# A change to a kernel

A Trainium2 kernel in Tile for eight cores. Each change is traced through the code before it is run; then its result is given, and at the end why.

## The inputs

From the reference program:

~~~python
kernel_name = 'mk_adaln_d2_jaxref_r8_0a9a56'
~~~

The reference program's inputs, by name, type and shape, before any split over the cores:

~~~text
L0_attn_x: bfloat16 [4, 512, 128]
L0_attn_Wqkv: bfloat16 [384, 128]
L0_attn_Wout: bfloat16 [128, 128]
L0_attn_bout: bfloat16 [128]
L0_ffn_rms_w: bfloat16 [128]
L0_ffn_gate_w: bfloat16 [8, 128]
L0_ffn_W1: bfloat16 [8, 128, 512]
L0_ffn_b1: bfloat16 [8, 512]
L0_ffn_W2: bfloat16 [8, 512, 128]
L0_ffn_b2: bfloat16 [8, 128]
L0_c: bfloat16 [4, 128]
L0_wmod: bfloat16 [128, 768]
L1_attn_past_states: bfloat16 [2, 1, 256, 128]
L1_attn_Wq: bfloat16 [128, 128]
L1_attn_bq: bfloat16 [128]
L1_attn_Wk: bfloat16 [128, 128]
L1_attn_bk: bfloat16 [128]
L1_attn_Wv: bfloat16 [128, 128]
L1_attn_bv: bfloat16 [128]
L1_attn_Wo: bfloat16 [128, 128]
L1_attn_bo: bfloat16 [128]
L1_attn_Wrq: bfloat16 [128, 128]
L1_attn_brq: bfloat16 [128]
L1_attn_Wrk: bfloat16 [128, 128]
L1_attn_brk: bfloat16 [128]
L1_attn_Wrv: bfloat16 [128, 128]
L1_attn_brv: bfloat16 [128]
L1_attn_Wg: bfloat16 [256, 128]
L1_attn_bg: bfloat16 [128]
L1_ffn_Wg: bfloat16 [128, 8]
L1_ffn_W1: bfloat16 [8, 128, 512]
L1_ffn_W3: bfloat16 [8, 128, 512]
L1_ffn_W2: bfloat16 [8, 512, 128]
L1_c: bfloat16 [4, 128]
L1_wmod: bfloat16 [128, 768]
~~~

## The kernel

This version passes the check below.

~~~python
import contextlib
import numpy as np
import concourse.bass as bass
import concourse.tile as tile
from concourse import mybir
from concourse.libnrt import (
    PhysicalAddress,
    get_dma_mask_from_physical,
    logical_to_physical_core_id,
)
F32 = mybir.dt.float32
BF = mybir.dt.bfloat16
FH = mybir.dt.float16
ALU = mybir.AluOpType
ACTF = mybir.ActivationFunctionType
AX = mybir.AxisListType
SCALE = 8.0 ** -0.5
NEG = -1.0e30
def input_shard_spec():
    b = ("core_a", "core_b")
    return {
        "L0_attn_x": (b, None, None),
        "L0_c": (b, None),
        "L1_c": (b, None),
    }
def _tables():
    cols = {}
    parts = []
    off = 0
    def add(name, a):
        nonlocal off
        a = np.asarray(a, np.float32)
        cols[name] = (off, a.shape[1])
        parts.append(a)
        off += a.shape[1]
    p = np.arange(128)
    r = p % 32
    add("ident", np.eye(128))
    add("sgq", -1.0 * ((r >= 8) & (r < 16))[:, None])
    sk = -1.0 * ((r >= 16) & (r < 24))
    add("sgk", (sk + (r == 24) + (r == 25))[:, None])
    add("hm", np.stack([p // 32 == j for j in range(4)], 1))
    add("aug", np.stack([r == 24, r == 25], 1))
    add("e0", np.broadcast_to(p[:, None] == 0, (128, 128)))
    add("iota8", np.broadcast_to(np.arange(8), (128, 8)))
    mk = np.zeros((2, 128, 64), np.float32)
    mq = np.zeros((2, 128, 256), np.float32)
    for c in range(2):
        a = np.arange(64)
        mk[c] = np.where(p[:, None] <= 2 * a[None] + c, 0.0, NEG)
        mq[c] = np.where(np.arange(256)[None] <= 2 * p[:, None] + c, 0.0, NEG)
    common = np.concatenate(parts, 1)
    return common, cols, np.concatenate([mk, mq], 2)
class Ordered:
    def __init__(self, tc, eng):
        self.tc, self.eng, self.after = tc, eng, None
    def __getattr__(self, name):
        f = getattr(self.eng, name)
        def call(*a, **k):
            r = f(*a, **k)
            if self.after is not None and hasattr(r, "ins"):
                info = mybir.DependencyInfo(mybir.DependencyClass.NoSync, mybir.DependencyReason.DATA)
                self.tc.add_manual_dep(r.ins, self.after.ins.name, info, reason="issue order")
            return r
        return call
def kernel(tc, ins, outs):
    nc = tc.nc
    out = outs[0]
    G = nc.gpsimd
    V, S, T = Ordered(tc, nc.vector), Ordered(tc, nc.scalar), Ordered(tc, nc.tensor)
    common, cols, percore = _tables()
    groups = [list(range(8))]
    NCOM = common.shape[1]
    com_d = nc.inline_tensor(common, name="com_tab")
    per_d = nc.inline_tensor(percore, name="per_tab")
    pid = nc.partition_id()
    par = pid % 2
    st = contextlib.ExitStack()
    with st:
        wp = st.enter_context(tc.sbuf_pool(name="w", bufs=1))
        sp = st.enter_context(tc.sbuf_pool(name="s", bufs=2))
        pmx = st.enter_context(tc.psum_pool(name="pmx", bufs=3))
        pex = st.enter_context(tc.psum_pool(name="pex", bufs=2))
        po = st.enter_context(tc.psum_pool(name="po", bufs=1))
        pm = st.enter_context(tc.psum_pool(name="pm", bufs=2))
        def bmx():
            return pmx.tile([128, 512], F32, name="mx")
        def bex():
            return pex.tile([128, 512], F32, name="ex")
        def misc(dt=F32):
            return pm.tile([128, 512 if dt == F32 else 1024], dt, name="misc")
        x0 = ins["L0_attn_x"]
        SY = nc.sync
        def load(name, shape, ap, eng=None, dt=BF):
            t = wp.tile(shape, dt, name=name)
            (eng or SY).dma_start(out=t[:], in_=ap)
            return t
        def col(name, v, eng=None):
            return load(name, [128, 1], v.rearrange("(d o) -> d o", o=1), eng)
        xf = load("xf", [128, 4, 128], x0[0].rearrange("(t p) d -> p t d", p=128))
        com = load("com", [128, NCOM], com_d[:, :], S, F32)
        c0 = load("c0", [128, 1], ins["L0_c"].rearrange("o k -> k o"))
        wqkv = load("wqkv", [128, 3, 128], ins["L0_attn_Wqkv"].rearrange("(s e) d -> e s d", s=3), S)
        wmod0 = load("wmod0", [128, 768], ins["L0_wmod"][:, :])
        per = load("per", [128, 320], per_d[bass.ds(par, 1)].rearrange("o p f -> (o p) f"), G, F32)
        xo = load("xo", [128, 2, 128], x0[0].rearrange("(b a c) d -> a c b d", c=2, b=2)[:, bass.ds(par, 1)].rearrange("a c b d -> a (c b) d"), G)
        wout = load("wout", [128, 128], ins["L0_attn_Wout"][:, :])
        gatew = load("gatew", [8, 128], ins["L0_ffn_gate_w"][:, :])
        bout_bc = load("bout_bc", [128, 128], ins["L0_attn_bout"].rearrange("(o d) -> o d", o=1).to_broadcast([128, 128]))
        rmsw = col("rmsw", ins["L0_ffn_rms_w"])
        past = load("past", [128, 4, 128], ins["L1_attn_past_states"].rearrange("q b (t p) d -> p (q b t) d", p=128))
        wl = {}
        c1 = load("c1", [128, 1], ins["L1_c"].rearrange("o k -> k o"))
        wmod1 = load("wmod1", [128, 768], ins["L1_wmod"][:, :])
        for n in ("Wrk", "Wrv", "Wq", "Wk", "Wv", "Wo", "Wrq"):
            wl[n] = load("l1" + n, [128, 128], ins["L1_attn_" + n][:, :])
        wg2 = load("wg2", [128, 2, 128], ins["L1_attn_Wg"].rearrange("(s d) e -> d s e", s=2))
        bl = {}
        for n in ("bv", "bo", "brv", "bg"):
            bl[n] = col("l1" + n, ins["L1_attn_" + n])
        wgate1 = load("wgate1", [128, 8], ins["L1_ffn_Wg"][:, :])
        b1p = wp.tile([128, 512], BF, name="b1p")
        b2p = wp.tile([128, 1024], BF, name="b2p")
        biasq = wp.tile([128, 2, 512], BF, name="biasq")
        mpl_s, mpl_r, mpad = [], [], []
        for blk in range(2):
            a = wp.tile([128, 4, 4, 32], FH, name=f"mpls{blk}")
            V.memset(a[:], 0.0)
            mpl_s.append(a)
            a = wp.tile([128, 4, 4, 32], FH, name=f"mplr{blk}")
            V.memset(a[:], 0.0)
            mpl_r.append(a)
            a = wp.tile([128, 128], FH, name=f"mpad{blk}")
            V.memset(a[:], 0.0)
            mpad.append(a)
        pts = [wp.tile([128, 512], FH, name=f"pt{i}") for i in range(8)]
        pt_n = [0]
        def next_pt(kind):
            pt_n[0] += 1
            return pts[pt_n[0] % 4 + 4 * kind] if kind < 2 else pts[pt_n[0] % 8]
        va0 = wp.tile([128, 4, 16, 17], FH, name="va0")
        var = wp.tile([128, 4, 16, 17], FH, name="var")
        va1 = wp.tile([128, 4, 16, 17], FH, name="va1")
        for a in (va0, var, va1):
            V.memset(a[:, :, :, 16:17], 1.0)
        V.memset(b1p[:], 0.0)
        mh = wp.tile([128, 8], F32, name="mh")
        G.memset(mh[:], -0.5)
        kz0 = wp.tile([128, 16, 512], FH, name="kz0")
        kzr = wp.tile([128, 16, 512], FH, name="kzr")
        for i in range(4):
            G.memset(kz0[:, 4 * i:4 * i + 4].rearrange("p a b -> p (a b)").bitcast(F32), 0.0)
        zero = wp.tile([128, 1], F32, name="zero")
        V.memset(zero[:], 0.0)
        for i, t in enumerate(pts):
            if i < 4:
                V.memset(t[:].rearrange("p (a k) -> p a k", a=2)[:, :, 0:64], 0.0)
            else:
                V.memset(t[:, 0:64], 0.0)
        w1 = load("w1", [128, 8, 512], ins["L0_ffn_W1"].rearrange("e d f -> d e f"))
        w2 = load("w2", [128, 8, 4, 128], ins["L0_ffn_W2"].rearrange("e (f c) d -> f e c d", c=4))
        SY.dma_start(out=b1p[0:8, :], in_=ins["L0_ffn_b1"][:, :])
        f1 = load("f1", [128, 8, 512], ins["L1_ffn_W1"].rearrange("e d f -> d e f"))
        def tab(name):
            o, n = cols[name]
            return com[:, o:o + n]
        hT1 = wp.tile([128, 2, 2, 128], FH, name="hT1")
        hTp = wp.tile([128, 2, 2, 128], FH, name="hTp")
        every = wp.tile([128, 2, 8, 128], BF, name="every")
        S.activation(every[:].rearrange("p k r d -> p (k r d)").bitcast(F32), com[:, 0:1].to_broadcast([128, 1024]), ACTF.Copy, scale=0.0)
        cc = st.enter_context(tc.collective(replica_groups=groups, shared_outs=[hTp[:], every[:]], sems=4))
        sem_x = cc.sems[0:2]
        sem_g = cc.sems[2:4]
        idf = tab("ident")
        idb = wp.tile([128, 128], BF, name="idb")
        V.tensor_copy(idb[:], idf)
        sgq, sgk, aug, iota8, hm = tab("sgq"), tab("sgk"), tab("aug"), tab("iota8"), tab("hm")
        acopy = lambda o, i: S.activation(o, i, ACTF.Copy)
        idh = wp.tile([128, 128], FH, name="idh")
        acopy(idh[:], idf)
        hmb = wp.tile([128, 4, 128], FH, name="hmb")
        acopy(hmb[:], hm.unsqueeze(2).to_broadcast([128, 4, 128]))
        mkb = wp.tile([128, 64], BF, name="mkb")
        mqb = wp.tile([128, 256], BF, name="mqb")
        e0 = wp.tile([128, 128], BF, name="e0")
        mark = {}
        def rstd(ms_ap, n, eps, nm):
            r = sp.tile([128, n], F32, name=f"r{n}{nm}")
            v = sp.tile([128, n], F32, name=f"v{n}{nm}")
            mark["eps"] = V.tensor_scalar(v[:], ms_ap, eps, None, ALU.add)
            G.tensor_tensor(r[:], v[:], mh[:, 0:n], ALU.pow)
            return r
        def stats(aps, nm):
            n = len(aps)
            bs = sp.tile([128, n, 6], F32, name=f"bs{n}{nm}")
            mv = sp.tile([128, n, 2], F32, name=f"mv{n}{nm}")
            for i, a in enumerate(aps):
                V.bn_stats(bs[:, i], a)
                V.bn_aggr(mv[:, i], bs[:, i])
            return mv
        def lnorm(dst_list, aps, nm):
            mv = stats(aps, nm)
            r = rstd(mv[:, :, 1], len(aps), 1e-5, nm)
            if nm == "a":
                G.tensor_scalar(one[:], r[:, 0:1], 0.0, 1.0, ALU.mult, ALU.add)
            for i, a in enumerate(aps):
                mark["z"] = V.tensor_scalar(dst_list[i], a, mv[:, i, 0:1], r[:, i:i + 1], ALU.subtract, ALU.mult)
        one = wp.tile([128, 1], F32, name="one")
        zf = wp.tile([128, 4, 128], F32, name="zf")
        lnorm([zf[:, i] for i in range(4)], [xf[:, i] for i in range(4)], "a")
        gcopy = lambda o, i: G.tensor_scalar(o, i, one[:], None, ALU.mult)
        gcopy(mqb[:], per[:, 64:320])
        gcopy(mkb[:], per[:, 0:64])
        gzero = lambda o: gcopy(o, zero[:].to_broadcast([128, o.shape[1]]))
        gzero(b2p[:].bitcast(F32))
        gzero(biasq[:].rearrange("p a b -> p (a b)").bitcast(F32))
        SY.dma_start(out=b2p[0:1, :], in_=ins["L0_ffn_b2"].rearrange("(o e) d -> o (e d)", o=1))
        for i, n in enumerate(("bq", "brq")):
            for r in range(3):
                SY.dma_start(out=biasq[0:1, i].rearrange("p (h z) -> p h z", z=32)[:, :, 8 * r:8 * r + 8],
                             in_=ins["L1_attn_" + n].rearrange("(o h e) -> o h e", o=1, e=8))
        def mods(ct, wm, nm):
            sg = sp.tile([128, 1], F32, name="sg")
            S.activation(sg[:], ct[:], ACTF.Tanh, scale=0.5)
            sc = sp.tile([128, 1], F32, name="sc")
            hc = sp.tile([128, 1], F32, name="hc")
            V.tensor_scalar(hc[:], ct[:], 0.5, None, ALU.mult)
            V.scalar_tensor_tensor(sc[:], sg[:], 1.0, hc[:], ALU.add, ALU.mult)
            s3 = wp.tile([128, 3], BF, name="s3" + nm)
            rs = sp.tile([128, 1], F32, name="rs_")
            V.tensor_copy(s3[:, 0:1], sc[:])
            V.tensor_tensor(rs[:], sc[:], s3[:, 0:1], ALU.subtract)
            V.tensor_copy(s3[:, 1:2], rs[:])
            V.tensor_tensor(s3[:, 2:3], rs[:], s3[:, 1:2], ALU.subtract)
            ps = misc()
            for s in range(6):
                for k in range(3):
                    T.matmul(ps[:, s:s + 1], wm[:, s * 128:(s + 1) * 128], s3[:, k:k + 1], start=(k == 0), stop=(k == 2))
            mt = wp.tile([128, 6], F32, name="mt" + nm)
            V.tensor_copy(mt[:], ps[:, 0:6])
            V.tensor_scalar(mt[:, 1:2], mt[:, 1:2], 1.0, None, ALU.add)
            if nm == "1":
                V.tensor_scalar(mt[:, 4:5], mt[:, 4:5], 1.0, None, ALU.add)
            s0 = 2 if nm == "0" else 5
            n = 768 - 128 * s0
            mr = wp.tile([128, 6 - s0, 128], F32, name="mr" + nm)
            ps = misc()
            for k in range(3):
                T.matmul(ps[:, 0:n], s3[:, k:k + 1].to_broadcast([128, 128]), wm[:, 128 * s0:768], start=(k == 0), stop=(k == 2))
            S.activation(mr[:].rearrange("p s d -> p (s d)"), ps[:, 0:n], ACTF.Copy)
            def clampg(g, n, neg=-0.25):
                a = sp.tile([128, n], F32, name=f"cga{n}")
                b = sp.tile([128, n], F32, name=f"cgb{n}")
                V.tensor_scalar(b[:], g, neg, None, ALU.min)
                V.scalar_tensor_tensor(a[:], g, 0.25, b[:], ALU.max, ALU.subtract)
                V.scalar_tensor_tensor(a[:], g, 0.0, a[:], ALU.is_ge, ALU.mult)
                V.tensor_tensor(g, a[:], b[:], ALU.add)
            if nm == "1":
                clampg(mt[:, 2:3], 1)
                clampg(mr[:, 0], 128)
                return mt, mr
            def finish():
                pos = wp.tile([128, 1], F32, name="pos")
                V.tensor_scalar(pos[:], hf[:, 256:257], 0.0, 1.0, ALU.mult, ALU.add)
                neg = wp.tile([128, 1], F32, name="neg")
                V.tensor_scalar(neg[:], pos[:], -0.25, None, ALU.mult)
                V.tensor_scalar(mr[:, 2], mr[:, 2], pos[:], None, ALU.add)
                clampg(mr[:, 0], 128, neg[:])
                clampg(mr[:, 3], 128, neg[:])
            return mt, mr, finish
        mt0, mr0, mods0_end = mods(c0, wmod0, "0")
        def replicate(name, src, eng):
            t = wp.tile([128, 4, 4, 32], BF, name=name)
            G.memset(t[:, :, :, 24:32], 0.0)
            for r in range(3):
                eng(t[:, :, :, 8 * r:8 * r + 8], src.rearrange("p (g j e) -> p g j e", g=4, j=4))
            return t
        def trps(src, n=128):
            ps = misc(BF)
            T.transpose(ps[:, 0:n], src, idb[0:n, 0:n])
            return ps[:, 0:n]
        wq0 = replicate("wq0", trps(wqkv[:, 0]), acopy)
        wk0 = replicate("wk0", trps(wqkv[:, 1]), acopy)
        wv0 = wp.tile([128, 128], BF, name="wv0")
        acopy(wv0[:], trps(wqkv[:, 2]))
        woutT = wp.tile([128, 128], F32, name="woutT")
        acopy(woutT[:], trps(wout[:]))
        gwT = wp.tile([128, 8], F32, name="gwT")
        acopy(gwT[:], trps(gatew[:], 8))
        gcopy(e0[:], tab("e0"))
        e2 = wp.tile([128, 128], BF, name="e2")
        G.tensor_scalar(e2[:], tab("e0"), one[:], 2.0, ALU.mult, ALU.mult)
        wrk1 = replicate("wrk1", wl["Wrk"][:], gcopy)
        wk1 = replicate("wk1", wl["Wk"][:], gcopy)
        wq1 = replicate("wq1", wl["Wq"][:], gcopy)
        wrq1 = replicate("wrq1", wl["Wrq"][:], gcopy)
        wo1 = wp.tile([128, 128], F32, name="wo1")
        gcopy(wo1[:], wl["Wo"][:])
        wgt = wp.tile([128, 8], F32, name="wgt")
        gcopy(wgt[:], wgate1[:])
        for i in range(8):
            gzero(kzr[:, 2 * i:2 * i + 2].rearrange("p a b -> p (a b)").bitcast(F32))
        def ksplit(dst, ps, np_):
            t = sp.tile([128, 512], FH, name="kst")
            n = 512 // np_
            for p in range(np_):
                S.activation(t[:, n * p:n * p + n], ps[:, n * p:n * p + n], ACTF.Identity, bias=aug[:, p:p + 1])
            V.scalar_tensor_tensor(dst, t[:], sgk[:, 0:1], ps, ALU.mult, ALU.add)
        def vsplit(va, kb, n, ps):
            v = ps.rearrange("p (k h e) -> p k h e", k=n, h=16)
            for k in range(n):
                S.activation(va[:, kb + k, :, 0:8], v[:, k], ACTF.Copy)
                V.tensor_tensor(va[:, kb + k, :, 8:16], v[:, k], va[:, kb + k, :, 0:8], ALU.subtract)
        def qsplit(ps):
            t = sp.tile([128, 512], FH, name="qst")
            q = sp.tile([128, 4, 128], FH, name="qs")
            for i in range(2):
                c_ = slice(256 * i, 256 * i + 256)
                S.activation(t[:, c_], ps[:, c_], ACTF.Copy)
                V.scalar_tensor_tensor(q[:, 2 * i:2 * i + 2].rearrange("p g q -> p (g q)"), t[:, c_], sgq[:, 0:1], ps[:, c_], ALU.mult, ALU.add)
            return q
        def qmask(q):
            m = sp.tile([128, 4, 4, 128], FH, name="qm")
            for g in range(2):
                V.tensor_tensor(m[:, g], q[:, g].unsqueeze(1).to_broadcast([128, 4, 128]), hmb[:], ALU.mult)
            for j in range(4):
                S.activation(m[:, 2:4, j], q[:, 2:4], ACTF.Copy, scale=hm[:, j:j + 1])
            return m[:].rearrange("p g j q -> p (g j) q")
        def attn_half(st_, ks, blk):
            qs, qm = st_["q"], st_["qm"]
            mpl = mpl_s[blk]
            cq = sp.tile([128, 4, 128], FH, name="cq")
            st_["cq"] = cq
            mh2 = sp.tile([128, 2, 4, 4], F32, name="mh2")
            for hf_ in range(2):
                for un in range(8):
                    b = bmx()
                    g, j = un // 2, 2 * un % 4
                    for i in range(2):
                        T.matmul(b[:, 256 * i:256 * i + 256], qm[:, 2 * un + i], ks[:, g, 256 * hf_:256 * hf_ + 256], start=True, stop=True)
                    V.tensor_reduce(mh2[:, hf_, g, j:j + 2], b[:].rearrange("p (a t) -> p a t", a=2), AX.X, ALU.max, negate=True)
                    if hf_ and un % 4 == 3:
                        V.tensor_tensor(mpl[:, g - 1:g + 1, :, 24], mh2[:, 0, g - 1:g + 1], mh2[:, 1, g - 1:g + 1], ALU.min)
                        max_rows(mpl, g, cq, qs)
                    yield
        def max_rows(mpl, g, cq, qs):
            mps = misc()
            for i, k in enumerate((g - 1, g)):
                T.matmul(mps[:, i * 128:(i + 1) * 128], mpl[:, k].rearrange("p j z -> p (j z)"), idh[:], start=True, stop=True)
            V.tensor_tensor(cq[:, g - 1:g + 1], mps[:, 0:256].rearrange("p (g q) -> p g q", q=128), qs[:, g - 1:g + 1], ALU.add)
        def attn_max(st_, qa, ka, P, causal, blk):
            qs = st_["q"]
            mpl = (mpl_s if P == 1 else mpl_r)[blk]
            cq = sp.tile([128, 4, 128], FH, name="cq")
            st_["cq"] = cq
            small = causal and blk == 0
            for un in range(8 if small else 16):
                b = bmx()
                if small:
                    for i in range(2):
                        h = 2 * un + i
                        T.matmul(b[:, 256 * i:256 * i + 256], idb[:], mqb[:], start=True, stop=False)
                        T.matmul(b[:, 256 * i:256 * i + 256], qa(h), ka(h)[:, 0:256], start=False, stop=True)
                    h0, n = 2 * un, 2
                else:
                    h0, n = un, 1
                    if causal:
                        T.matmul(b[:, 256:512], idb[:], mqb[:], start=True, stop=False)
                        T.matmul(b[:, 256:512], qa(h0), ka(h0)[:, 256:512], start=False, stop=True)
                        T.matmul(b[:, 0:256], qa(h0), ka(h0)[:, 0:256], start=True, stop=True)
                    else:
                        T.matmul(b[:], qa(h0), ka(h0), start=True, stop=True)
                g, j = h0 // 4, h0 % 4
                if P == 2:
                    V.tensor_reduce(mpl[:, g, j, 24:26], b[:].rearrange("p (q t) -> p q t", q=2), AX.X, ALU.max, negate=True)
                else:
                    V.tensor_reduce(mpl[:, g, j:j + n, 24], b[:].rearrange("p (a t) -> p a t", a=n), AX.X, ALU.max, negate=True)
                if (h0 + n) % 8 == 0:
                    max_rows(mpl, g, cq, qs)
                yield
        def attn_exp(key, st_, kz, va, P, causal, blk):
            cq = st_["cq"]
            t1 = sp.tile([128, 2, 2, 16, 8], F32, name="t1")[:, 0:P]
            small = causal and blk == 0
            kind = (0 if small else 1) if causal else 2
            for p in range(P):
                ot = po.tile([128, 512], F32, name="o")
                o = ot[:, 0:272].rearrange("p (h e) -> p h e", h=16)
                oc = lambda h, kb: h if P == 1 else 8 * (kb // 2) + h % 8
                pend = []
                for un in range(8 if small or P == 2 else 16):
                    if small:
                        pcs = [(256 * i + 128 * s, 2 * un + i, 1 - s, 64 * (1 - s)) for i in range(2) for s in range(2)]
                    elif causal:
                        pcs = [(128 * s, un, 3 - s, 64 * (s == 0)) for s in range(4)]
                    elif P == 2:
                        pcs = [(256 * i + 128 * s, 8 * p + 2 * (un // 2) + i, 2 * (un % 2) + s, 0) for i in range(2) for s in range(2)]
                    else:
                        pcs = [(128 * s, un, s, 0) for s in range(4)]
                    b = bex()
                    for c_, h, kb, q0 in pcs:
                        diag = causal and kb >= (0 if small else 2)
                        T.matmul(b[:, c_ + q0:c_ + 128], kz[:, h, kb * 128:(kb + 1) * 128], cq[:, h // 4, q0:128], start=True, stop=not diag)
                        if diag:
                            T.matmul(b[:, c_ + q0:c_ + q0 + 64], idb[:], mkb[:], start=False, stop=True)
                    pt = next_pt(kind)
                    if small:
                        v = lambda t: t[:].rearrange("p (a k) -> p a k", a=2)[:, :, 64:256]
                    elif causal:
                        v = lambda t: t[:, 64:512]
                    else:
                        v = lambda t: t[:]
                    S.activation(v(pt), v(b), ACTF.Exp, scale=SCALE)
                    def pv(pcs=pcs, pt=pt):
                        hs_ = [x[1] for x in pcs]
                        for k, (c_, h, kb, q0) in enumerate(pcs):
                            T.matmul(o[:, oc(h, kb)], pt[:, c_:c_ + 128], va[:, kb, h], start=(k == 0 or hs_[k - 1] != h),
                                     stop=(k == len(pcs) - 1 or hs_[k + 1] != h))
                    pend.append(pv)
                    if len(pend) > 2:
                        pend.pop(0)()
                    yield
                for f_ in pend:
                    f_()
                rc = sp.tile([128, 16], F32, name="rc")
                V.reciprocal(rc[:], o[:, :, 16])
                if P == 1:
                    V.tensor_tensor(t1[:, p].rearrange("p l h e -> p h l e"), o[:, :, 0:16].rearrange("p h (l e) -> p h l e", l=2),
                                    rc[:].unsqueeze(2).unsqueeze(3).to_broadcast([128, 16, 2, 8]), ALU.mult)
                else:
                    for i in range(2):
                        V.tensor_tensor(t1[:, i, :, 8 * p:8 * p + 8].rearrange("p l h e -> p h l e"),
                                        o[:, 8 * i:8 * i + 8, 0:16].rearrange("p h (l e) -> p h l e", l=2),
                                        rc[:, 8 * i:8 * i + 8].unsqueeze(2).unsqueeze(3).to_broadcast([128, 8, 2, 8]), ALU.mult)
                yield
            ps = misc()
            n = 2 * P
            tv = t1.rearrange("p a l h e -> p (a l) (h e)")
            for k in range(n):
                T.matmul(ps[:, 0:128], tv[:, k], idf, start=(k == 0), stop=(k == n - 1))
            st_["c"] = ps[:, 0:128]
            yield
        tp = misc()
        for i in range(4):
            T.transpose(tp[:, i * 128:(i + 1) * 128], zf[:, i], idf)
        hf = wp.tile([128, 512], F32, name="hf")
        hTs = wp.tile([128, 2, 512], FH, name="hTs")
        for c_ in (slice(0, 256), slice(256, 512)):
            S.activation(hTs[:, 0, c_], tp[:, c_], ACTF.Identity, scale=mt0[:, 1:2], bias=mt0[:, 0:1])
            V.tensor_scalar(hf[:, c_], tp[:, c_], mt0[:, 1:2], mt0[:, 0:1], ALU.mult, ALU.add)
            V.tensor_tensor(hTs[:, 1, c_], hf[:, c_], hTs[:, 0, c_], ALU.subtract)
        hq = wp.tile([128, 2, 2, 128], FH, name="hq")
        for l in range(2):
            V.tensor_copy(hq[:, l], hTs[:, l].rearrange("p (b a c) -> p c b a", c=2, b=2)[:, bass.ds(par, 1)].rearrange("p c b a -> p (c b) a"))
        def spread(kz, ks, g0, ng, c0_, n):
            kv = kz[:].rearrange("p (g j) k -> p j g k", j=4)
            for j in range(4):
                r_ = slice(32 * j, 32 * j + 32)
                SY.dma_start(out=kv[r_, j, g0:g0 + ng, c0_:c0_ + n], in_=ks[r_, g0:g0 + ng, c0_:c0_ + n])
        def keys(ks, kz, w, parts, aug_half, bank):
            for g in range(4):
                b = bank()
                for k, a in enumerate(parts):
                    T.matmul(b[:], w[:, g].rearrange("p j z -> p (j z)"), a, start=(k == 0), stop=(k == len(parts) - 1))
                ksplit(ks[:, g], b[:], 2 if aug_half else 1)
                if g % 2:
                    spread(kz, ks, g - 1, 2, 0, 512)
                yield
        def values(va, kb, w, parts):
            ps = misc()
            for i, pl in enumerate(parts):
                for k, a in enumerate(pl):
                    T.matmul(ps[:, i * 128:(i + 1) * 128], a, w, start=(k == 0), stop=(k == len(pl) - 1))
            vsplit(va, kb, len(parts), ps[:, 0:128 * len(parts)])
        ks0 = wp.tile([128, 4, 512], FH, name="ks0")
        kz1 = kz0
        xb = wp.tile([128, 2, 128], F32, name="xb")
        gab = wp.tile([128, 128], F32, name="gab")
        rmsf = wp.tile([128, 1], F32, name="rmsf")
        def l0_consts():
            mods0_end()
            V.tensor_tensor(woutT[:], woutT[:], mr0[:, 0], ALU.mult)
            V.tensor_tensor(gab[:], mr0[:, 0], bout_bc[:], ALU.mult)
            for blk in range(2):
                V.tensor_tensor(xb[:, blk], xo[:, blk], gab[:], ALU.add)
            V.tensor_copy(rmsf[:], rmsw[:])
        ksr = wp.tile([128, 4, 512], FH, name="ksr")
        prep = {}
        def prep_gen():
            prep["m1"] = mods(c1, wmod1, "1")
            yield
            tp = misc(BF)
            for i in range(4):
                T.transpose(tp[:, i * 128:(i + 1) * 128], past[:, i], idb[:])
            pT = wp.tile([128, 512], BF, name="pT")
            acopy(pT[:], tp[:, 0:512])
            yield
            yield from keys(ksr, kzr, wrk1, [pT[:]], True, bmx)
            bf = wp.tile([128, 4], F32, name="bf")
            for i, n in enumerate(("bv", "bo", "brv", "bg")):
                V.tensor_copy(bf[:, i:i + 1], bl[n][:])
            bop = wp.tile([128, 1], F32, name="bop")
            ps = misc()
            T.matmul(ps[:, 0:1], wl["Wo"][:], bl["bv"][:], start=True, stop=True)
            V.tensor_tensor(bop[:], ps[:, 0:1], bf[:, 1:2], ALU.add)
            bgh = wp.tile([128, 1], F32, name="bgh")
            V.tensor_scalar(bgh[:], bf[:, 3:4], 0.5, None, ALU.mult)
            prep["bop"], prep["bgh"], prep["brv"] = bop, bgh, bf[:, 2:3]
            yield
            values(var, 0, wl["Wrv"][:], [[pT[:, kb * 128:(kb + 1) * 128]] for kb in range(4)])
            yield
        x1 = wp.tile([128, 2, 128], F32, name="x1")
        x2 = wp.tile([128, 2, 128], F32, name="x2")
        x3 = wp.tile([128, 2, 128], F32, name="x3")
        def bc_mask(m8, pool):
            r = []
            for i in range(2):
                bv = pool()[:].rearrange("p (e q) -> p e q", e=4)
                for e in range(4):
                    T.matmul(bv[:, e], m8[:, 4 * i + e:4 * i + e + 1].to_broadcast([128, 128]), idh[:], start=True, stop=True)
                r.append(bv)
            return r
        def top8(lps):
            lg = lps
            v8 = sp.tile([128, 8], F32, name="v8")
            i8 = sp.tile([128, 8], mybir.dt.uint32, name="i8")
            V.max(v8[:], lg)
            V.max_index(i8[:], v8[:], lg)
            i8f = sp.tile([128, 8], F32, name="i8f")
            V.tensor_copy(i8f[:], i8[:])
            return lg, v8, i8f
        def exchange(blk):
            for arm in tc.SwitchCoreId([mybir.EngineType.Pool], n=512):
                lg = arm.logical
                peer = lg - lg % 8 + ((lg % 8) ^ 1)
                pd = logical_to_physical_core_id(peer, arm.node_id_4, trn_type="TRN2")
                ps_ = logical_to_physical_core_id(lg, arm.node_id_4, trn_type="TRN2")
                pa = PhysicalAddress.from_phys(pd)
                mask = get_dma_mask_from_physical(ps_, pd)
                cc.remote_dma(hTp[:, blk], hT1[:, blk], remote_sem=sem_x[blk], pid=pa.pnc, routing_id=pa.rid, dma_engine_mask=mask)
        def l0_query(st_, blk):
            ps = misc()
            for g in range(4):
                for l in range(2):
                    T.matmul(ps[:, g * 128:(g + 1) * 128], wq0[:, g].rearrange("p j z -> p (j z)"), hq[:, l, blk], start=(l == 0), stop=(l == 1))
            st_["q"] = qsplit(ps[:])
            st_["qm"] = qmask(st_["q"])
        def l0_tail(st_, blk):
            ct = sp.tile([128, 128], F32, name="ct")
            acopy(ct[:], st_["c"])
            yield
            ps = misc()
            T.matmul(ps[:, 0:128], ct[:], woutT[:], start=True, stop=True)
            yield
            V.tensor_tensor(x1[:, blk], ps[:, 0:128], xb[:, blk], ALU.add)
            z = sp.tile([128, 128], F32, name="z")
            mv = stats([x1[:, blk]], "b")
            r = rstd(mv[:, :, 1], 1, 1e-5, "b")
            V.scalar_tensor_tensor(z[:], x1[:, blk], mv[:, 0, 0:1], mr0[:, 2], ALU.subtract, ALU.mult)
            yield
            V.scalar_tensor_tensor(z[:], z[:], r[:], mr0[:, 1], ALU.mult, ALU.add)
            ms = sp.tile([128, 1], F32, name="ms")
            zq = sp.tile([128, 128], F32, name="zq")
            S.activation(zq[:], z[:], ACTF.Square, scale=128.0 ** -0.5, accum_out=ms[:])
            r = rstd(ms[:], 1, 1e-6, "c")
            yield
            zh = sp.tile([128, 128], F32, name="zh")
            mark["zh"] = V.tensor_scalar(zh[:], z[:], r[:], None, ALU.mult)
            yield
            tp = misc()
            T.transpose(tp[:, 0:128], zh[:], idf)
            xn = sp.tile([128, 128], F32, name="xn")
            S.activation(xn[:], tp[:, 0:128], ACTF.Copy, scale=rmsf[:])
            xs = sp.tile([128, 2, 128], FH, name="xs")
            V.tensor_scalar(xs[:, 0], tp[:, 0:128], rmsf[:], None, ALU.mult)
            yield
            V.tensor_tensor(xs[:, 1], xn[:], xs[:, 0], ALU.subtract)
            yield
            ps = misc()
            T.matmul(ps[:, 0:8], xn[:], gwT[:], start=True, stop=True)
            lg, v8, i8f = top8(ps[:, 0:8])
            yield
            nm = sp.tile([128, 1], F32, name="nm")
            V.tensor_scalar(nm[:], v8[:, 0:1], -1.0, None, ALU.mult)
            ex = sp.tile([128, 8], F32, name="ex")
            se = sp.tile([128, 1], F32, name="se")
            S.activation(ex[:], lg, ACTF.Exp, bias=nm[:], accum_out=se[:])
            rs = sp.tile([128, 1], F32, name="rs")
            V.reciprocal(rs[:], se[:])
            mp = mpad[blk]
            V.tensor_scalar(mp[:, 0:8], iota8, i8f[:, 0:1], None, ALU.is_equal)
            mw = sp.tile([128, 8], F32, name="mw")
            V.tensor_scalar(mw[:], mp[:, 0:8], rs[:], 0.5, ALU.mult, ALU.mult)
            yield
            mb = bc_mask(mp[:, 0:8], bmx)
            ps = misc()
            T.matmul(ps[:, 0:128], mp[:], idh[:], start=True, stop=True)
            mbs = sp.tile([128, 8, 128], FH, name="mbs")
            xm = sp.tile([128, 2, 8, 128], FH, name="xm")
            for i in range(2):
                h_ = slice(4 * i, 4 * i + 4)
                acopy(mbs[:, h_], mb[i])
                for l in range(2):
                    V.tensor_tensor(xm[:, l, h_], mbs[:, h_], xs[:, l].unsqueeze(1).to_broadcast([128, 4, 128]), ALU.mult)
                yield
            mT = sp.tile([128, 128], FH, name="mT")
            acopy(mT[:], ps[:, 0:128])
            hp = misc()
            hs = sp.tile([128, 2, 4, 128], FH, name="hs")
            hsv = hs[:].rearrange("p l c q -> p l (c q)")
            th = sp.tile([128, 512], F32, name="th")
            hsf = sp.tile([128, 512], F32, name="hsf")
            def w1_part(fc):
                for e in range(8):
                    for l in range(2):
                        T.matmul(hp[:, fc * 128:(fc + 1) * 128], w1[:, e].rearrange("p (f c) -> p c f", c=4)[:, fc], xm[:, l, e], start=(e == 0 and l == 0), stop=False)
                    if e == 3:
                        yield
                T.matmul(hp[:, fc * 128:(fc + 1) * 128], b1p[:].rearrange("p (f c) -> p c f", c=4)[:, fc], mT[:], start=False, stop=True)
                yield
            def silu_half(k):
                c_ = slice(256 * k, 256 * k + 256)
                S.activation(th[:, c_], hp[:, c_], ACTF.Tanh, scale=0.5)
                V.scalar_tensor_tensor(hsf[:, c_], th[:, c_], 1.0, hp[:, c_], ALU.add, ALU.mult)
                acopy(hsv[:, 0, c_], hsf[:, c_])
                V.tensor_tensor(hsv[:, 1, c_], hsf[:, c_], hsv[:, 0, c_], ALU.subtract)
            yield from w1_part(0)
            yield from w1_part(1)
            silu_half(0)
            yield from w1_part(2)
            yield from w1_part(3)
            silu_half(1)
            yield
            b = [bex(), bex()]
            for k in range(2):
                for g in range(2):
                    if k == 0:
                        T.matmul(b[g][:], e2[:], b2p[:, 512 * g:512 * g + 512], start=True, stop=False)
                    for l in range(2):
                        for fc in (2 * k, 2 * k + 1):
                            st_["w2"] = T.matmul(b[g][:].rearrange("p (e d) -> p e d", e=4), hs[:, l, fc], w2[:, 4 * g:4 * g + 4, fc], start=False, stop=(k == 1 and l == 1 and fc == 3))
                        yield
            bv = lambda e: b[e // 4][:, (e % 4) * 128:(e % 4 + 1) * 128]
            acc = [sp.tile([128, 128], F32, name=f"acc{i}") for i in range(2)]
            for e in range(4):
                if e < 2:
                    V.tensor_scalar(acc[e][:], bv(e), mw[:, e:e + 1], None, ALU.mult)
                else:
                    V.scalar_tensor_tensor(acc[e % 2][:], bv(e), mw[:, e:e + 1], acc[e % 2][:], ALU.mult, ALU.add)
            yield
            for e in range(4, 8):
                V.scalar_tensor_tensor(acc[e % 2][:], bv(e), mw[:, e:e + 1], acc[e % 2][:], ALU.mult, ALU.add)
            st_["acc"] = V.tensor_tensor(acc[1][:], acc[0][:], acc[1][:], ALU.add)
            t = sp.tile([128, 128], F32, name="t0")
            V.tensor_tensor(t[:], acc[1][:], mr0[:, 3], ALU.mult)
            st_["x2"] = V.tensor_tensor(x2[:, blk], t[:], x1[:, blk], ALU.add)
            yield
            z1 = sp.tile([128, 128], F32, name="z")
            lnorm([z1[:]], [x2[:, blk]], "d")
            st_["eps"], st_["z"] = mark["eps"], mark["z"]
            yield
            tp = misc()
            T.transpose(tp[:, 0:128], z1[:], idf)
            yield
            h1 = sp.tile([128, 128], F32, name="h1")
            mt1 = prep["m1"][0]
            S.activation(hT1[:, blk, 0], tp[:, 0:128], ACTF.Identity, scale=mt1[:, 1:2], bias=mt1[:, 0:1])
            V.tensor_scalar(h1[:], tp[:, 0:128], mt1[:, 1:2], mt1[:, 0:1], ALU.mult, ALU.add)
            st_["hT"] = V.tensor_tensor(hT1[:, blk, 1], h1[:], hT1[:, blk, 0], ALU.subtract)
            exchange(blk)
            yield
        def adv(g, n=1000):
            for _ in range(n):
                try:
                    next(g)
                except StopIteration:
                    return
        def until(g, st_, key):
            while key not in st_:
                adv(g, 1)
        def merge(*jobs):
            tot = max(n for _, n in jobs)
            done = [0] * len(jobs)
            for t in range(1, tot + 1):
                for i, (g, n) in enumerate(jobs):
                    while done[i] * tot < n * t:
                        adv(g, 1)
                        done[i] += 1
        A = [{}, {}]
        f3, f2 = w1, w2
        ks1 = ks0
        def key_part(part, src):
            c_ = slice(128 * part, 128 * part + 128)
            b = bmx()
            for g in range(4):
                for l in range(2):
                    T.matmul(b[:, g * 128:(g + 1) * 128], wk1[:, g].rearrange("p j z -> p (j z)"), src[:, l], start=(l == 0), stop=(l == 1))
            t = sp.tile([128, 512], FH, name="kst")
            S.activation(t[:], b[:], ACTF.Identity, bias=aug[:, 0:1])
            V.scalar_tensor_tensor(ks1[:, :, c_], t[:].rearrange("p (g k) -> p g k", g=4), sgk[:, 0:1], b[:].rearrange("p (g k) -> p g k", g=4), ALU.mult, ALU.add)
            yield
        def val_part(part, src):
            values(va1, part, wl["Wv"][:], [[src[:, l] for l in range(2)]])
        def qproj(w, parts, bi):
            ps = misc()
            for g in range(4):
                for k, a in enumerate(parts):
                    T.matmul(ps[:, g * 128:(g + 1) * 128], w[:, g].rearrange("p j z -> p (j z)"), a, start=(k == 0), stop=False)
                T.matmul(ps[:, g * 128:(g + 1) * 128], biasq[:, bi, g * 128:(g + 1) * 128], e0[:], start=False, stop=True)
            return qsplit(ps[:])
        def l1_mid(st_, blk):
            bop = prep["bop"]
            ct = sp.tile([128, 128], F32, name="ct")
            acopy(ct[:], st_["c"])
            yield
            ps = misc()
            T.matmul(ps[:, 0:128], wo1[:], ct[:], start=True, stop=True)
            yield
            oT = sp.tile([128, 128], F32, name="oT")
            os_ = sp.tile([128, 2, 128], FH, name="os")
            S.activation(os_[:, 0], ps[:, 0:128], ACTF.Identity, bias=bop[:])
            V.tensor_scalar(oT[:], ps[:, 0:128], bop[:], None, ALU.add)
            V.tensor_tensor(os_[:, 1], oT[:], os_[:, 0], ALU.subtract)
            st_["q"] = qproj(wrq1, [os_[:, 0], os_[:, 1]], 1)
            st_["oT"], st_["os"] = oT, os_
            yield
        def l1_mix(st_, blk):
            oT, os_ = st_["oT"], st_["os"]
            mt1, bgh, brv = prep["m1"][0], prep["bgh"], prep["brv"]
            rT = sp.tile([128, 128], F32, name="rT")
            rTh = sp.tile([128, 128], FH, name="rTh")
            S.activation(rTh[:], st_["c"], ACTF.Identity, scale=0.5, bias=brv)
            V.tensor_scalar(rT[:], st_["c"], 0.5, brv, ALU.mult, ALU.add)
            yield
            ps = misc()
            for l in range(2):
                T.matmul(ps[:, 0:128], wg2[:, 0], os_[:, l], start=(l == 0), stop=False)
            T.matmul(ps[:, 0:128], wg2[:, 1], rTh[:], start=False, stop=True)
            tg = sp.tile([128, 128], F32, name="tg")
            S.activation(tg[:], ps[:, 0:128], ACTF.Tanh, scale=0.5, bias=bgh[:])
            df = sp.tile([128, 128], F32, name="df")
            V.tensor_tensor(df[:], rT[:], oT[:], ALU.subtract)
            V.tensor_scalar(df[:], df[:], mt1[:, 2:3], 0.5, ALU.mult, ALU.mult)
            og = sp.tile([128, 128], F32, name="og")
            V.tensor_scalar(og[:], oT[:], mt1[:, 2:3], None, ALU.mult)
            yield
            mx = sp.tile([128, 128], F32, name="mx")
            V.scalar_tensor_tensor(mx[:], tg[:], 1.0, df[:], ALU.add, ALU.mult)
            V.tensor_tensor(mx[:], mx[:], og[:], ALU.add)
            yield
            tp = misc()
            T.transpose(tp[:, 0:128], mx[:], idf)
            yield
            V.tensor_tensor(x3[:, blk], x2[:, blk], tp[:, 0:128], ALU.add)
            z = sp.tile([128, 128], F32, name="z")
            lnorm([z[:]], [x3[:, blk]], "e")
            yield
            tp = misc()
            T.transpose(tp[:, 0:128], z[:], idf)
            yield
            xf3 = sp.tile([128, 128], F32, name="xn")
            xn = sp.tile([128, 128], FH, name="xn3")
            V.tensor_scalar(xf3[:], tp[:, 0:128], mt1[:, 4:5], mt1[:, 3:4], ALU.mult, ALU.add)
            S.activation(xn[:], tp[:, 0:128], ACTF.Identity, scale=mt1[:, 4:5], bias=mt1[:, 3:4])
            st_["xn"] = xn
            yield
            ps = misc()
            T.matmul(ps[:, 0:8], xf3[:], wgt[:], start=True, stop=True)
            lg, v8, i8f = top8(ps[:, 0:8])
            yield
            dd = sp.tile([128, 1], F32, name="dd")
            V.tensor_tensor(dd[:], v8[:, 0:1], v8[:, 1:2], ALU.subtract)
            th = sp.tile([128, 1], F32, name="th1")
            S.activation(th[:], dd[:], ACTF.Tanh, scale=0.5)
            ma = sp.tile([128, 8], F32, name="ma")
            V.tensor_scalar(ma[:], iota8, i8f[:, 0:1], 0.5, ALU.is_equal, ALU.mult)
            mb_ = sp.tile([128, 8], F32, name="mb_")
            V.tensor_scalar(mb_[:], iota8, i8f[:, 1:2], 0.5, ALU.is_equal, ALU.mult)
            md = sp.tile([128, 8], F32, name="md")
            V.tensor_tensor(md[:], ma[:], mb_[:], ALU.subtract)
            V.tensor_tensor(ma[:], ma[:], mb_[:], ALU.add)
            m8 = sp.tile([128, 8], FH, name="m8")
            V.scalar_tensor_tensor(m8[:], md[:], th[:], ma[:], ALU.mult, ALU.add)
            yield
            mb = bc_mask(m8[:], bmx)
            xm = sp.tile([128, 2, 8, 128], FH, name="xm")[:, 0]
            for i in range(2):
                V.tensor_tensor(xm[:, 4 * i:4 * i + 4], mb[i], xn[:].unsqueeze(1).to_broadcast([128, 4, 128]), ALU.mult)
            st_["xm"] = xm
            yield
        def l1_ffn_a(st_, blk):
            xn = st_["xn"]
            st_["sl"] = []
            for e in range(8):
                b1 = bex()
                for fc in range(4):
                    T.matmul(b1[:, fc * 128:(fc + 1) * 128], f1[:, e].rearrange("p (f c) -> p c f", c=4)[:, fc], xn[:], start=True, stop=True)
                sl = kz1[:, 8 * blk + e]
                S.activation(sl, b1[:], ACTF.Silu)
                st_["sl"].append(sl)
                yield
        def l1_ffn_b(st_, blk):
            xm = st_["xm"]
            yt = po.tile([128, 512], F32, name="o")
            y = yt[:, 0:128]
            pend = []
            for e in range(8):
                b3 = bmx()
                for fc in range(4):
                    T.matmul(b3[:, fc * 128:(fc + 1) * 128], f3[:, e].rearrange("p (f c) -> p c f", c=4)[:, fc], xm[:, e], start=True, stop=True)
                g = ks1[:, e % 4].rearrange("p (c q) -> p c q", c=4)
                V.tensor_tensor(ks1[:, e % 4], b3[:], st_["sl"][e], ALU.mult)
                def last(e=e, g=g):
                    for fc in range(4):
                        T.matmul(y, g[:, fc], f2[:, e, fc], start=(e == 0 and fc == 0), stop=(e == 7 and fc == 3))
                pend.append(last)
                if e > 1:
                    pend.pop(0)()
                yield
            for f_ in pend:
                f_()
            t = sp.tile([128, 128], F32, name="t0")
            V.tensor_tensor(t[:], y, prep["m1"][1][:, 0], ALU.mult)
            V.tensor_tensor(every[:, blk, 0], t[:], x3[:, blk], ALU.add)
            yield
        def gather(blk):
            for arm in tc.SwitchCoreId([mybir.EngineType.Pool], n=512):
                lg = arm.logical
                rk = lg % 8
                if rk != 0:
                    pd = logical_to_physical_core_id(lg - rk, arm.node_id_4, trn_type="TRN2")
                    ps_ = logical_to_physical_core_id(lg, arm.node_id_4, trn_type="TRN2")
                    pa = PhysicalAddress.from_phys(pd)
                    mask = get_dma_mask_from_physical(ps_, pd)
                    cc.remote_dma(every[:, blk, rk], every[:, blk, 0], remote_sem=sem_g[blk], pid=pa.pnc, routing_id=pa.rid, dma_engine_mask=mask)
        def finish(blk):
            for arm in tc.SwitchCoreId([mybir.EngineType.Pool], n=512):
                if arm.logical % 8 == 0:
                    cc.wait_inc(sem_g[blk], 16 * 3 + 8 * 4, acquire=[every[:, blk]])
            SY.dma_start(out=out.rearrange("b (k a c) d -> k a b (c d)", c=2, k=2)[blk], in_=every[:, blk].rearrange("p (b c) d -> p b (c d)", c=2))
        B = [{}, {}]
        def l1_query(blk):
            B[blk]["q"] = qproj(wq1, [hT1[:, blk, l] for l in range(2)], 0)
            B[blk]["qm"] = qmask(B[blk]["q"])
        def l1_keys(blk):
            yield from key_part(2 * blk, hT1[:, blk])
            if not blk:
                l1_query(blk)
                yield
            cc.wait_inc(sem_x[blk], 16, acquire=[hTp[:, blk]])
            yield from key_part(2 * blk + 1, hTp[:, blk])
            spread(kz1, ks1, 0, 4, 256 * blk, 256)
        def l1_late():
            for blk in range(2):
                val_part(2 * blk, hT1[:, blk])
                yield
                val_part(2 * blk + 1, hTp[:, blk])
                yield
            l1_query(1)
            yield
        def l1_back(blk):
            yield from attn_exp("", B[blk], kz1, va1, 1, False, blk)
            yield from l1_mid(B[blk], blk)
        def l1_rec(blk):
            yield from attn_exp("", B[blk], kzr, var, 2, False, blk)
            yield from l1_mix(B[blk], blk)
        def l0_vals():
            values(va0, 0, wv0[:], [[hTs[:, l, kb * 128:(kb + 1) * 128] for l in range(2)] for kb in range(4)])
            yield
        def l0_back(blk):
            yield from attn_exp("", A[blk], kz0, va0, 1, True, blk)
            yield from l0_tail(A[blk], blk)
        k0 = keys(ks0, kz0, wk0, [hTs[:, 0], hTs[:, 1]], False, bex)
        m0, m1 = [attn_max(A[i], lambda h, i=i: A[i]["qm"][:, h], lambda h: ks0[:, h // 4], 1, True, i) for i in range(2)]
        l0_query(A[0], 0)
        adv(k0, 1)
        adv(m0, 1)
        adv(k0, 1)
        adv(m0, 2)
        adv(k0, 1)
        adv(m0, 2)
        adv(k0, 1)
        l0_query(A[1], 1)
        adv(m0, 2)
        adv(l0_vals())
        l0_consts()
        adv(m0)
        b0, b1 = l0_back(0), l0_back(1)
        merge((m1, 8), (b0, 8))
        pg = prep_gen()
        merge((m1, 8), (b0, 6), (b1, 6))
        merge((b1, 12), (b0, 8), (pg, 2))
        def behind(v, g, n=1, t=None):
            V.after, T.after = v, t
            adv(g, n)
            V.after = T.after = None
        merge((b1, 3), (b0, 4))
        behind(mark["eps"], pg)
        merge((b1, 1), (b0, 1))
        behind(mark["eps"], pg)
        merge((b1, 1), (b0, 1))
        behind(mark["zh"], pg)
        merge((b1, 7), (b0, 10))
        merge((b1, 10), (b0, 6))
        adv(b0)
        behind(A[0]["hT"], pg, 2)
        q0 = l1_keys(0)
        adv(b1, 2)
        adv(q0, 2)
        until(b1, A[1], "z")
        behind(A[1]["eps"], q0, 9, A[1]["w2"])
        m0 = attn_half(B[0], ks1, 0)
        behind(A[1]["z"], m0, 2, A[1]["w2"])
        adv(b1)
        SY.dma_start(out=f3[:], in_=ins["L1_ffn_W3"].rearrange("e d f -> d e f"))
        SY.dma_start(out=f2[:], in_=ins["L1_ffn_W2"].rearrange("e (f c) d -> f e c d", c=4))
        merge((l1_keys(1), 3), (m0, 4))
        m1 = attn_max(B[1], lambda h: B[1]["qm"][:, h], lambda h: ks1[:, h // 4], 1, False, 1)
        recm = lambda i: attn_max(B[i], lambda h: B[i]["q"][:, h // 4], lambda h: kzr[:, h], 2, False, i)
        e0_, e1_ = l1_back(0), l1_back(1)
        lt = l1_late()
        merge((m0, 6), (lt, 4))
        merge((m0, 4), (e0_, 4), (lt, 1))
        adv(m0), adv(lt)
        merge((m1, 6), (e0_, 12))
        merge((m1, 2), (e0_, 1))
        merge((m1, 8), (e0_, 4), (e1_, 6))
        adv(e0_), adv(m1), adv(pg)
        m0 = recm(0)
        r0, r1 = l1_rec(0), l1_rec(1)
        merge((m0, 5), (e1_, 10))
        merge((m0, 2), (e1_, 1))
        merge((m0, 9), (e1_, 4), (r0, 7))
        adv(e1_), adv(m0)
        m1 = recm(1)
        merge((m1, 6), (r0, 11))
        merge((m1, 4), (r0, 3))
        merge((m1, 6), (r0, 2), (r1, 6))
        adv(m1)
        merge((r1, 10), (r0, 4))
        merge((r1, 3), (r0, 4))
        adv(r0)
        fa, fb = l1_ffn_a(B[0], 0), l1_ffn_b(B[0], 0)
        merge((r1, 2), (fa, 4))
        merge((r1, 5), (fa, 4), (fb, 6))
        adv(fb)
        gather(0)
        fa, fb = l1_ffn_a(B[1], 1), l1_ffn_b(B[1], 1)
        adv(r1, 1)
        merge((r1, 3), (fa, 7))
        adv(r1), adv(fa)
        finish(0)
        adv(fb)
        gather(1)
        finish(1)
~~~

## The check

Each version is built for the chip and then run in the instruction-level simulator with its race detector on. The run must end, and the outputs must be finite and agree with the reference within bounds. A version can fail by a data race, a semaphore race, a deadlock, NaN or inf, wrong values, a read of memory that it has not written, or a refusal by the build. The simulator fills memory that was never written with NaN and refuses most reads of bytes that still belong to an earlier tile. Tile gives a tile its slot at its first write; tiles of one tag take their slots in the order in which the code first writes them, while other ready work may be reordered; a deadlock over slots is found when the kernel is built.

## Change 1, to the kernel above

~~~diff
--- before.py
+++ after.py
@@ -410,7 +410,7 @@
                         v = lambda t: t[:, 64:512]
                     else:
                         v = lambda t: t[:]
-                    S.activation(v(pt), v(b), ACTF.Exp, scale=SCALE)
+                    mark["exp"] = S.activation(v(pt), v(b), ACTF.Exp, scale=SCALE)
                     def pv(pcs=pcs, pt=pt):
                         hs_ = [x[1] for x in pcs]
                         for k, (c_, h, kb, q0) in enumerate(pcs):
@@ -924,14 +924,15 @@
         adv(m0), adv(lt)
         merge((m1, 6), (e0_, 12))
         merge((m1, 2), (e0_, 1))
-        merge((m1, 8), (e0_, 4), (e1_, 6))
+        adv(e0_, 4)
+        merge((m1, 8), (e1_, 6))
         adv(e0_), adv(m1), adv(pg)
         m0 = recm(0)
         r0, r1 = l1_rec(0), l1_rec(1)
         merge((m0, 5), (e1_, 10))
-        merge((m0, 2), (e1_, 1))
-        merge((m0, 9), (e1_, 4), (r0, 7))
-        adv(e1_), adv(m0)
+        adv(e1_)
+        merge((m0, 11), (r0, 7))
+        adv(m0)
         m1 = recm(1)
         merge((m1, 6), (r0, 11))
         merge((m1, 4), (r0, 3))
@@ -940,15 +941,16 @@
         merge((r1, 10), (r0, 4))
         merge((r1, 3), (r0, 4))
         adv(r0)
+        adv(r1, 9)
+        S.after = mark["exp"]
         fa, fb = l1_ffn_a(B[0], 0), l1_ffn_b(B[0], 0)
-        merge((r1, 2), (fa, 4))
-        merge((r1, 5), (fa, 4), (fb, 6))
+        merge((fa, 8), (fb, 6))
+        S.after = None
         adv(fb)
         gather(0)
         fa, fb = l1_ffn_a(B[1], 1), l1_ffn_b(B[1], 1)
-        adv(r1, 1)
-        merge((r1, 3), (fa, 7))
-        adv(r1), adv(fa)
+        adv(r1)
+        adv(fa)
         finish(0)
         adv(fb)
         gather(1)
~~~

### Trace

1. The diff, hunk by hunk.
 - Hunk 1: in `attn_exp`, the Exp's return value is kept in `mark["exp"]`. No buffer changes.
 - Hunk 2a: `merge((m1, 8), (e0_, 4), (e1_, 6))` becomes `adv(e0_, 4)` followed by `merge((m1, 8), (e1_, 6))`. This touches, among others, the tags `misc`, `ct`, `qst`, `qs`.
 - Hunk 2b: the rest of `e1_` now runs right after `merge((m0, 5), (e1_, 10))`, and the two later merges become `merge((m0, 11), (r0, 7))`. This touches, among others, `cq`, `mx`, `ex`, `o`, `misc`, `qs`.
 - Hunk 3: `adv(r1, 9)` moves ahead of `fa`. `S.after = mark["exp"]` covers `merge((fa, 8), (fb, 6))`, and the remaining steps of `r1` run after `gather(0)`. This touches, among others, `xm`, `xn3`, `o`, `ex`, `mx`, `misc`.

2. `mark["exp"]`: does the handle fit its use? `Ordered.call` reads `self.after.ins.name`, and `mark["eps"]` already travels the same way as the return value of a wrapped call. The last Exp traced before `S.after` is set belongs to `r1`. Only the Silus of `fa` carry the edge, because `l1_ffn_b` issues nothing on `S`. The Exp is traced earlier on the same engine, so the edge points backward and closes no cycle.

3. Hunk 2a, step counts. For `P == 1` not causal, `attn_exp` yields 16 times in the `un` loop, once after the division and once after `st_["c"]`, which is 18. `l1_mid` adds 3, so there are 21 steps. `e0_` has had 4 + 12 + 1 = 17, so the four moved steps are 18 to 21: the sum into `c`, `ct`, the output projection and the new `B[0]["q"]`.
 - Tag `o` has one buffer. The last reader of `e0_`'s `o` is the division in step 17. `e1_` first writes its own in its third step, when `len(pend) > 2`. Not both live.
 - Tag `qs` has two buffers. The old `B[0]["q"]` was last read in the finished `attn_half`, and `B[1]["q"]` stays live for `m1`. The new `B[0]["q"]` therefore finds a slot.
 - `e1_` starts after `m1` has made 8 steps. `max_rows` for g = 0, 1 runs in step 8 (`(h0 + n) % 8 == 0` at h0 = 7), so heads 0 to 5 of `e1_` read a written `cq`. Closed.

4. Hunk 2b, `adv(e1_)`: is everything it reads written? It had 6 + 10 = 16 steps, so steps 17 to 21 remain. `m1` was finished by `adv(m1)`. The new `B[1]["q"]` takes the slot of the old one, whose last reader was `m1`, while `B[0]["q"]` holds the other slot. That holds.

5. Hunk 2b, `merge((m0, 11), (r0, 7))`: does `r0` read rows of `cq` that `m0` has already produced? `m0 = recm(0)` is `attn_max` with P = 2 and `causal` False, so `small` is False, `range(16)` applies, and `h0, n = un, 1`. At its start it runs `cq = sp.tile([128, 4, 128], FH, name="cq")` and `st_["cq"] = cq`. The only writer of this tile is `max_rows`, called under `if (h0 + n) % 8 == 0`. This is first met at un = 7, the eighth step, which writes `cq[:, 0:2]`; the second is at un = 15, which writes `cq[:, 2:4]`.

6. Steps of `m0` before the merge. `merge((m0, 5), (e1_, 10))` has tot = 10; at its end `m0` has made 5 steps. The removed `merge((m0, 2), (e1_, 1))` brought it to 7. The new code goes from 5 straight to the long merge; 5 + 11 = 16 covers all steps, so the total is kept and the start is not.

7. The merge by hand, with tot = 11. A job advances while `done * tot < n * t`.
 - t = 1: for `m0`, 0 < 11, one step, total 6. For `r0`, 0 * 11 < 7, one step; then 11 < 7 is false. `r0` has done 1.
 - t = 2: `m0` total 7. For `r0`, 11 < 14, a second step; then 22 < 14 is false.
 - t = 3: `m0` total 8, the first `max_rows`. For `r0`, 22 < 21 is false, no step.
 - t = 6: `m0` total 11; for `r0`, 33 < 42 gives its fourth step.
 - t = 11: `m0` total 16, `r0` 7 steps.
 So two steps of `r0` are traced before the first write of `cq`.

8. What do those two steps touch? `l1_rec(0)` enters `attn_exp` with P = 2, and `cq = st_["cq"]` is the new tile, since `recm(0)` replaced the entry in its first step. At p = 0, un = 0, `pcs` has heads 0 and 1 with kb 0 and 1. Each piece runs `T.matmul(b[...], kz[:, h, ...], cq[:, h // 4, q0:128], start=True, ...)` at once; only the `pv` part is deferred through `pend`. `cq[:, 0]` is read as the moving operand in both steps.

9. Could dependency tracking still put the write first? Dependencies come from the access history in traced order. At the read, the tile has no writer, so no read-after-write edge exists; the later `max_rows` is instead ordered behind the read. A slot is given at first write, so at the read the tile has none of its own.

10. The former order, for comparison: with `m0` at 7 and tot = 9, t = 1 ran step 8 of `m0` (the `max_rows`) before step 1 of `r0`. The removed two-step merge supplied that margin.

11. Hunk 3, briefly. For P = 2 `attn_exp` yields 9 + 9 + 1 = 19, and `l1_mix` 10 more. `r1` stands at 6 + 10 + 3 + 9 = 28, past `m8`, with only its `xm` step left. Its `o` is released before `fb` writes `yt`. `xn3` and `xm` each have two live tiles for two buffers. `B[0]["xm"]` comes from the completed `r0`. Nothing fails here.

12. Weighing. The handle, the `e0_` move and the late reordering hold. The read of `cq[:, 0]` in `r0`'s first two steps precedes every write of that tile in traced order, on every schedule. The forecast is a read of a tile never written, met before any NaN or wrong value could reach an output.

Verdict before the run: it reads memory that it has not written, or goes out of bounds (chance of passing: 3 in 100).

### Result

The version read memory that it had not written, or went out of bounds.

~~~text
concourse.bass_interp.WorkerFailure: Worker process crashed during simulation: 1 (exit code 1), 2 (exit code 1), 3 (exit code 1), 4 (exit code 1), 7 (exit code 1), 8 (exit code 1)
Worker 1 raised RuntimeError: Attempt to read data for sbuf tensor cq_3043 (id: 239) accessed memory that's potentially conflicting with
- cq_2051 (line 332, id: 222)
(The other workers' errors are in this exception's `raised`, and on stderr
~~~

## Trying a fix

Steps 7 and 8 found it: `cq_3043` is `recm(0)`'s unwritten tile, read by `r0` over slot bytes of `cq_2051`, whose line 332 falls in `attn_half`. The other workers' errors are not printed. The repair supplies seven `m0` steps before merging, keeping `adv(e1_)` early.

~~~diff
--- before.py
+++ after.py
@@ -932,5 +932,6 @@
         merge((m0, 5), (e1_, 10))
         adv(e1_)
-        merge((m0, 11), (r0, 7))
+        adv(m0, 2)
+        merge((m0, 9), (r0, 7))
         adv(m0)
         m1 = recm(1)
~~~

With `m0` at 7, round one of the merge runs its eighth step, writing `cq[:, 0:2]`, before `r0`'s first. The seven `r0` steps need heads 0 to 7 only, all in that half. The total stays 16, and no tile or buffer is added. A second fault hidden in the moved `e0_` steps or the late reordering remains possible, but their counts and slots held on recount. Chance of passing: 90 in 100.

The patched version passed the check.

The run confirms that the failing read is gone and that nothing else in the change fails the check; it was not run on a chip. `adv(m0, 2)` cures the fault: `max_rows` for groups 0 and 1 is traced just before `r0`'s first step. The change keeps its early `adv(e1_)`; only those two `m0` steps are no longer interleaved with `r0`. No hunk was tested alone, so none is proven by itself.

## Why change 1 failed

The rule stated with the check decides it: the simulator refuses most reads of bytes that still belong to an earlier tile, these among them, and Tile gives a tile its slot at its first write. The two-step merge had protected these lines.

A chip would be harmed: the code traces these reads before any write, so nothing makes them wait for it, and heads 0 and 1 would be scored with stale rows (not run).

The trace in hindsight. The forecast was right. Step 7 decided it, with steps 5, 6 and 8.

Two details are false. Step 7 says "t = 6: `m0` total 11; for `r0`, 33 < 42 gives its fourth step". The fourth step comes at t = 5, since 33 < 35; at t = 6, 44 < 42 is false and `r0` stands still. The two early steps are unaffected. Step 11 says that `xm` has two live tiles. In traced order it has one: `adv(fb)` makes the last reads of `B[0]["xm"]` before `adv(r1)` writes that of `B[1]`. Its conclusion about buffers is unaffected.

The result agrees with step 9's point that the tile had no bytes of its own at the read. The patched version keeps hunks 1, 2a and 3 and the `adv(e1_)` of hunk 2b, so its pass agrees with the conclusions of steps 2, 3, 4 and 11 in the simulator, taken together.

To carry over. When a merge of generators is rebalanced, recount each generator's position at the start of the new merge, not just its total, and check that each part of a shared tile is written, in traced order, before the other generator first reads that part.
